# A change to a kernel

A Trainium2 kernel in raw Bass. Each change is traced through the code before it is run; then its result is given, and at the end why.

## The inputs

The reference program's inputs, by name, type and shape:

~~~text
x: float32 [8, 64, 512]
ctx_1024: float32 [8, 512, 512]
L0_xattn_Wg: float32 [512, 512]
L0_xattn_bg: float32 [512]
L0_xattn_Wo: float32 [512, 512]
L0_xattn_bo: float32 [512]
L0_attn_Wq: float32 [512, 512]
L0_attn_Wk: float32 [512, 512]
L0_attn_Wv: float32 [512, 512]
L0_attn_Wb: float32 [4, 512]
L0_attn_conv_q: float32 [512, 4]
L0_attn_conv_k: float32 [512, 4]
L0_attn_conv_v: float32 [512, 4]
L0_attn_fir_s: float32 [4, 128, 3]
L0_attn_fir_m: float32 [4, 128, 15]
L0_attn_fir_l: float32 [4, 128, 63]
L0_attn_gate_w: float32 [4, 5, 512]
L0_attn_gate_b: float32 [4, 5]
L0_attn_log_temp: float32 [4, 1]
L0_attn_eps_param: float32 [4, 1]
L0_attn_norm_w: float32 [128]
L0_attn_Wo: float32 [512, 512]
L0_ffn_gate_w: float32 [8, 512]
L0_ffn_gate_bias: float32 [8]
L0_ffn_w1: float32 [8, 512, 512]
L0_ffn_w3: float32 [8, 512, 512]
L0_ffn_w2: float32 [8, 512, 512]
L0_ffn_sw1: float32 [1024, 512]
L0_ffn_sw3: float32 [1024, 512]
L0_ffn_sw2: float32 [512, 1024]
~~~

## The kernel

This version passes the check below. Parts that the changes do not touch are left out, as marked.

~~~python
from contextlib import ExitStack
import numpy as np
import concourse.bass as bass
from concourse import mybir
P = 128
B, L, D = 8, 64, 512
TK = 512
H, DV = 4, 128
NT = B * L // P
PAIR = P // L
DC = D // P
NTOK = B * L
KS, KM, KL, KC = 3, 15, 63, 4
NE, NSH, FF = 8, 2, 512
NX = NE + NSH
FC = FF // P
# ... lines 17 to 21 left out
NPROB = 5
# ... lines 23 to 39 left out
TOPK = 2
GB = 2
MINB = NTOK * TOPK // P
MAXB = MINB + NE - 1
PEEL = GB + 1
# ... lines 45 to 47 left out
K_NUM = K_THR + NTOK // P
NCONST = K_NUM + MAXB
F32 = mybir.dt.float32
F32R = mybir.dt.float32r
I32 = mybir.dt.int32
ALU = mybir.AluOpType
# ... lines 54 to 60 stand in the diff
        def sem(name):
            return stack.enter_context(nc.semaphore(name))
        x = sb("x", [P, NT, D])
        xnT = sb("xnT", [P, DC, NTOK])
        early = sb("early", [P, 3, 2048])
        cols = sb("cols", [P, NCOL])
        rows = sb("rows", [P, NROW])
# ... lines 68 to 73 stand in the diff
            ring = sb("ring", [P, 4, 8192], held=before)
            part = sb("part", [P, 3, 4, 512], held=before)
        w1s, w3s, raw1, raw3, raw2, hTe = ([None, None] for _ in range(6))
        w1s[0] = sb("w1a", [P, 2, 2048], F32R)
        raw1[1] = sb("raw1b", [P, 2048])
        raw2[1] = sb("raw2b", [P, 2048])
        hTe[0] = sb("hTa", [P, FC, 512])
        w3s[0] = sb("w3a", [P, 2, 2048], F32R)
        raw3[1] = sb("raw3b", [P, 2048])
        w1s[1] = sb("w1b", [P, 2, 2048], F32R)
        w3s[1] = sb("w3b", [P, 2, 2048], F32R)
        xe = sb("xe", [P, 2, DC, 512], F32R)
        with ExitStack() as shared_only:
            hTe[1] = sb("hTb", [P, FC, 512], held=shared_only)
            sb("unused", [P, 2, 512], held=shared_only)
            spread_rows = sb("spread_rows", [P, 2, NTOK], F32R, held=shared_only)
        w2b = sb("w2b", [P, 2, 2048], F32R)
        w2s = [xe[:, :, :, :].rearrange("p i c n -> p i (c n)"), w2b[:, :, :]]
        xg = sb("xg", [P, 2, D])
        xgT = sb("xgT", [P, 2, 2, 512], F32R)
        hTs = sb("hTs", [P, 2, 2, 512], F32R)
        yout = sb("yout", [P, 2, D])
        masks = consts[:, 0:NMASK * P].rearrange("p (m n) -> p m n", n=P)
        halves = consts[:, K_HALF:K_HALF + NHALF * L].rearrange("p (m n) -> p m n", n=L)
        bank = [stack.enter_context(nc.psum_tensor(f"bank{i}", [P, 512], F32)) for i in range(8)]
# ... lines 99 to 121 left out
            return v.rearrange("p (t n) -> p t n", t=NT)
        def spread_half(which):
            return halves[:, which, :].unsqueeze(1).broadcast_to([P, NT, L])
        plane = [vP, kP, qP]
        sq2 = xnT[:, 0:2, :]
# ... lines 127 to 138 stand in the diff
        stacked = [v.rearrange("p g (b l) -> p g b l", b=B) for v in stack_f]
        def by_batch(v):
            return v.rearrange("p (b l) -> p b l", b=B)
        branch = [part[:, i] for i in range(3)]
        at = [0]
# ... lines 144 to 149 left out
        rs_in, rs_y, rs_a, rs_b = take(32), take(32), take(32), take(32)
# ... lines 151 to 163 left out
        hot = [take(NT * NE).rearrange("p (t n) -> p t n", t=NT) for _ in range(TOPK)]
# ... lines 165 to 167 left out
        slot = take(TOPK * NT).rearrange("p (k t) -> p k t", k=TOPK)
        gates = take(TOPK * NT).rearrange("p (k t) -> p k t", k=TOPK)
        owner = take(MAXB * NE).rearrange("p (j e) -> p j e", j=MAXB)
        expert4 = take(GB)
        expert = take(MAXB + GB)
        rw1, rw2 = (take(NT * NE).rearrange("p (t n) -> p t n", t=NT) for _ in range(2))
        rq = take(NT)
        ld_x = [sem(f"ld_x{t}") for t in range(NT)]
        ld_masks, ld_cols, ld_rows, ld_wg, ld_wox, ld_wqkv, ld_wod = (
            sem(n) for n in ("ld_masks", "ld_cols", "ld_rows", "ld_wg", "ld_wox", "ld_wqkv", "ld_wod"))
        ld_ctxT = [sem(f"ld_ctxT{t}") for t in range(NT)]
        ld_ctx = [sem(f"ld_ctx{t}") for t in range(NT)]
        ld_bg = sem("ld_bg")
        ld_w1, ld_w3, ld_w2 = ([sem(f"ld_w{n}_{i}") for i in range(2)] for n in (1, 3, 2))
        ld_raw = [ld_w1, ld_w3, ld_w2]
        ld_xg = [sem(f"ld_xg{i}") for i in range(2)]
# ... lines 184 to 189 stand in the diff
        ld_stack = [sem(f"ld_stack{h}") for h in range(H)]
        stored = sem("stored")
        dve_step, act_step, pool_step = sem("dve_step"), sem("act_step"), sem("pool_step")
        names = ("pow_wanted", "pow_done", "pool_consts", "xn_ready", "xT_done", "xnT_ready", "y_done", "yT_ready",
                 "s_done", "bias_ready", "exp_done", "pT_done", "pT_ready",
                 "oT_done", "oT_ready", "proj_done", "x1_done", "gate_done", "gate_read", "gate_exp_wanted",
                 "gate_exp_done", "qkv_done", "lag0_done", "conv_done", "silu_done", "sq_done", "sumsq_done",
                 "vt_done", "bv_ready", "cc_ready", "ct_done", "ct_ready", "kq_done", "kq_ready", "kk_done",
                 "mt_ready", "at_done", "at_ready", "tt1_ready", "t1_done", "t1_ready", "lt_ready", "yl_done",
                 "yl_ready", "zz_done", "t_upd", "tt_upd", "u_done", "u_ready", "o_done",
                 "bc_done", "weighted", "summed", "o_ready", "osq_ready", "osum_done", "m_done", "x2_done", "rout_done",
# ... lines 201 to 208 stand in the diff
            for_count[s.name] = for_count.get(s.name, 0) + 1
            ins.then_inc(s, 1)
            return for_count[s.name]
        def after(eng, ins, s):
            eng.wait_ge(s, signal(ins, s))
# ... lines 214 to 217 left out
        def expert_of(eng, j):
            return eng.value_load(expert_i[0:1, bass.ds(j, 1)], min_val=0, max_val=NE - 1)
        def first_of_last(eng):
            eng.wait_ge(S["expert_ready"], 1)
            return eng.value_load(expert_i[0:1, MAXB + GB - 1:], min_val=FIRST, max_val=MAXB - PEEL)
        block = stack.enter_context(nc.Block())
        @block.sync
        def _(sp):
            sp.dma_start(x[:, 0], x_in[0]).then_inc(ld_x[0], 16)
            sp.dma_start(consts[:], masks_in).then_inc(ld_masks, 16)
            for t in range(1, NT):
                sp.dma_start(x[:, t], x_in[t]).then_inc(ld_x[t], 16)
# ... lines 230 to 235 stand in the diff
                sp.dma_start(ring[:, t, 4096:8192], ctx_in[t]).then_inc(ld_ctx[t], 16)
                if t == 0:
                    sp.dma_start(wox, wox_in).then_inc(ld_wox, 16)
            sp.wait_ge(S["oT_done"], 1)
            sp.dma_start(ring[:, 0, 0:6144], wqkv_in).then_inc(ld_wqkv, 16)
            sp.dma_start(ring[:, 0, 6144:8192], wod_in).then_inc(ld_wod, 16)
            def build_stack(h):
                sp.wait_ge(S["silu_done"], h + 1)
                if h == 0:
                    sp.wait_ge(S["proj_done"], NT)
                if h >= 2:
                    sp.wait_ge(S["fir_done"], h - 1)
                for j in range(STK):
                    for g in range(STK):
                        sp.dma_start(stack_f[h % 2][CG * j:CG * (j + 1), g, j:NTOK],
                                     vP[CG * g:CG * (g + 1), h, 0:NTOK - j]).then_inc(ld_stack[h], 16)
            def load_firw(h):
                if h < 2:
                    sp.wait_ge(S["qkv_done"], 3 * H)
                sp.dma_start(flat[:, FIRN * (h % 2):FIRN * (h % 2 + 1)], firw_in[h]).then_inc(ld_firw[h], 16)
# ... lines 256 to 263 left out
            sp.wait_ge(S["fir_done"], H)
            sp.wait_ge(S["sumsq_done"], 2 * H)
            def load_shared(which, e):
                sp.dma_start(raws[which][e][:, :] if e else raws[which][e],
                             wffn_in[NE + e, :, 2048 * which:2048 * (which + 1)]).then_inc(ld_raw[which][e], 16)
            for e in range(NSH):
# ... lines 270 to 272 left out
            sp.wait_ge(S["m_done"], NT * H)
            load_shared(2, 1)
            last_group = first_of_last(sp)
            def load_piece(j, r, which, expert):
                src = wffn_in[bass.ds(expert, 1), :, 2048 * which:2048 * (which + 1)].rearrange("o p n -> (o p) n")
                dst = raws[which][r % 2]
                sp.dma_start(dst[:, :] if r % 2 else dst, src).then_inc(ld_raw[which][r % 2], 16)
            def load_rows(j, r):
                if not isinstance(j, int) or j >= 2:
                    sp.wait_ge(S["xg_done"], j - 1)
                at = j * P
                sp.dma_start(xg[:, r % 2, :], xs[at:at + P] if isinstance(j, int) else xs[bass.ds(at, P)]).then_inc(
                    ld_xg[r % 2], 16)
            def load_up(j, r):
                expert = expert_of(sp, j)
                for which in range(2):
                    sp.wait_ge(w_lo[which], NSH + j - 1)
                    load_piece(j, r, which, expert)
                if isinstance(j, int) and j == 0:
                    sp.wait_ge(placed, 16 * TOPK * NT)
                load_rows(j, r)
            def load_down(j, r):
                expert = expert_of(sp, j)
                if isinstance(j, int) and j < NSH:
                    sp.wait_ge(S["sd_done"], NT)
                else:
# ... lines 299 to 304 stand in the diff
            with sp.Fori(0, last_group, GB) as done:
                for r in (1, 2):
                    load_up(done + GB + r, r)
                    load_down(done + GB + r - 1, r - 1)
            load_down(last_group + GB, 0)
            for t in range(NT):
                sp.wait_ge(S["acc_done"], t + 1)
                sp.dma_start(out[t], x[:, t]).then_inc(stored, 16)
            sp.wait_ge(stored, 16 * NT)
        @block.gpsimd
        def _(pool):
# ... lines 316 to 325 left out
            for pair in range(2):
                for l in range(NLV):
                    for h in (2 * pair, 2 * pair + 1):
                        pool.wait_ge(S["mt_ready"], h + 1)
                        pool.tensor_tensor(by_tile(lts[l][:, h]), by_tile(mt[:, h]), spread_half(HF_L1 + 1 + l),
                                           ALU.mult).then_inc(S["lt_ready"], 1)
            for h in range(H):
                pool.wait_ge(S["weighted"], 4 * h + 2)
                after(pool, pool.tensor_tensor(branch[0][:, h], branch[0][:, h], branch[1][:, h], ALU.add), pool_step)
                pool.wait_ge(S["weighted"], 4 * h + 4)
                after(pool, pool.tensor_tensor(branch[2][:, h], branch[2][:, h], vP[:, h], ALU.add), pool_step)
                pool.tensor_tensor(branch[0][:, h], branch[0][:, h], branch[2][:, h], ALU.add).then_inc(S["summed"], 1)
            def power_heads(n, lo, hi):
                pool.wait_ge(S["pow_wanted"], n)
                y, v = (by_heads(r)[:, :, lo:hi] for r in (rs_y, rs_in))
                pool.tensor_tensor(y, v, half[:, 0:1].unsqueeze(2).broadcast_to([P, NT, hi - lo]),
                                   ALU.pow).then_inc(S["pow_done"], 1)
            power_heads(2 * NT + 2, 0, 2)
            power_heads(2 * NT + 3, 2, 3)
# ... lines 345 to 366 stand in the diff
                pe.wait_ge(S["xn_ready"], layer * NT + t + 1)
                if layer == 0 and t == 0:
                    pe.wait_ge(ld_masks, 16)
                if t >= 2:
                    pe.wait_ge(S["xnT_ready"], layer * NT + t - 1)
# ... lines 372 to 378 left out
            for t in range(NT):
# ... lines 380 to 382 left out
                for c in range(DC):
                    for e in range(DC):
                        last = pe.matmul(bank[2 + t % 2][:, c * P:(c + 1) * P], wgT[:, e, c * P:(c + 1) * P],
                                         xnT[:, e, t * P:(t + 1) * P], start=(e == 0), stop=(e == DC - 1))
# ... lines 387 to 398 left out
            def values(t):
# ... lines 400 to 409 left out
                else:
                    pe.wait_ge(S["o_kept"], t - 1)
# ... lines 412 to 416 left out
                last.then_inc(S["pv_done"], 1)
            def turn_values(t):
                pe.wait_ge(S["o_kept"], t + 1)
# ... lines 420 to 445 left out
            pe.wait_ge(S["o_kept"], NT)
# ... lines 447 to 449 left out
            def gate_logits():
                pe.wait_ge(S["x1_done"], NT)
                for t in range(NT):
                    for c in range(DC):
                        last = pe.matmul(bank[3][:, 24 * t:24 * (t + 1)], xnT[:, c, t * P:(t + 1) * P],
# ... lines 455 to 485 left out
            def fir_rounds(h, lo, hi):
                for m in range(lo, hi):
                    if m == 0:
                        pe.wait_ge(S["stack_ready"], (STK - 1) * (h + 1))
                        pe.wait_ge(ld_firw[h], 16)
                        pe.wait_ge(S["fir_kept"], h)
# ... lines 492 to 495 left out
                    if m == FW - 1:
                        last.then_inc(S["fir_done"], 1)
# ... lines 498 to 503 left out
            pe.wait_ge(S["ct_lo"], 1)
            def spread(dst, row):
                pick_row = ident_r[0:24, row:row + 1].broadcast_to([24, P])
                pe.wait_ge(S["identr_ready"], 1)
# ... lines 508 to 597 left out
            def between_second(step):
# ... lines 599 to 602 left out
                if step == 2:
                    pe.wait_ge(S["fir_kept"], H)
# ... lines 605 to 641 left out
            def route_logits(t):
# ... lines 643 to 646 left out
                last.then_inc(S["rout_done"], 1)
# ... lines 648 to 656 left out
            def use_piece(which, n, r):
                pe.wait_ge(w_lo[which], n + 1)
                return piece(which, r)
            def use_raw(n, r):
                pe.wait_ge(ld_w2[r % 2], loaded(n, r))
                return raw2[r % 2][:, :].rearrange("p (f n) -> p f n", f=FC)
            def shared_up(e, f):
                n = e * FC + f
                if n >= 2:
                    pe.wait_ge(S["prod_ready"], n - 1)
# ... lines 667 to 672 left out
            def shared_down(t):
                w = [use_raw(e, e) for e in range(NSH)]
                pe.wait_ge(S["prod_ready"], NSH * FC)
                ts = slice(t * P, (t + 1) * P)
                products(bank[4 + t][:, :], [(hTe[e][:, f, ts], w[e][:, f, :]) for e in range(NSH)
                                             for f in range(FC)]).then_inc(S["sd_done"], 1)
# ... lines 679 to 682 left out
            anyone = ones[:, 0:1].broadcast_to([P, P])
# ... lines 684 to 690 left out
            for f in range(FC):
# ... lines 692 to 704 left out
            def routed_up(j, r, which, name):
                w = use_piece(which, NSH + j, r)
                if which == 0:
                    pe.wait_ge(S["xg_lo"], j + 1)
                read = S[("fsilu_done", "prod_ready")[which]]
                if isinstance(j, int) and j < 2:
                    pe.wait_ge(read, NSH * FC)
                    pe.wait_ge(S["x3_done"], NT)
                else:
                    pe.wait_ge(read, NSH * FC + j - 1)
# ... lines 715 to 717 left out
            def turn(j, r):
                pe.wait_ge(S["prod_ready"], NSH * FC + j + 1)
                if not isinstance(j, int) or j >= 1:
                    pe.wait_ge(S["hT_lo"], j)
                for f in range(FC):
                    last = pe.transpose(bank[2][:, f * P:(f + 1) * P], hraw[:, r % 2, f * P:(f + 1) * P], ident)
                last.then_inc(S["hr_done"], 1)
            def routed_down(j, r):
                pe.wait_ge(w_lo[2], j + 1)
                w = piece(2, r)
                pe.wait_ge(S["hT_lo"], j + 1)
                if not isinstance(j, int) or j >= 2:
                    pe.wait_ge(S["y_kept"], j - 1)
                products(bank[3 + 4 * (r % 2)][:, :],
                         [(hTs[:, r % 2, hi, f * P:(f + 1) * P], w[:, wi, f, :]) for f in range(FC)
                          for hi, wi in ((0, 0), (0, 1), (1, 0))]).then_inc(S["ye_done"], 1)
# ... lines 734 to 742 left out
            last_group = first_of_last(pe)
            turn_rows(0, 0)
            for j in range(2):
                step(j, j)
            with pe.Fori(0, last_group, GB) as done:
                J = done + GB
                for r in (0, 1):
# ... lines 750 to 756 stand in the diff
                act.wait_ge(S["xT_done"], layer * NT + t + 1)
                if layer == 1:
                    act.wait_ge(S["y_done"], NT)
                if layer == 2:
                    act.wait_ge(S["qkv_done"], 3 * H)
                act.activation(xnT[:, :, t * P:(t + 1) * P], bank[t % 2][:, :].rearrange("p (c n) -> p c n", c=DC),
# ... lines 763 to 772 left out
            for t in range(NT):
# ... lines 774 to 776 left out
                if t >= 2:
                    act.wait_ge(S["pv_done"], t - 1)
                act.activation(probsT_b[:, t % 2, :], bank[7][:, :], ACT.Copy).then_inc(S["pT_ready"], 1)
                act.wait_ge(S["pv_done"], t + 1)
                act.wait_ge(S["rs_ready"], t + 1)
                if t >= 2:
                    act.wait_ge(S["oT_done"], t - 1)
# ... lines 784 to 789 stand in the diff
            def gate_exp(n):
                act.wait_ge(S["gate_exp_wanted"], n)
                if n == 1:
                    after(act, act.activation(itemp, rows[:, R_TEMP:R_TEMP + H], ACT.Exp, scale=-1.0), act_step)
                    act.activation(beta, lg[:, :, 20:24], ACT.Exp, scale=-1.0).then_inc(S["gate_exp_done"], 1)
# ... lines 795 to 821 left out
            def keep_fir(h):
                act.wait_ge(S["fir_done"], h + 1)
                act.activation(branch[2][:, h], bank[7][:, :], ACT.Copy).then_inc(S["fir_kept"], 1)
# ... lines 825 to 874 left out
            for t in range(NT):
# ... lines 876 to 878 left out
                act.activation(xe[:, 0, :, t * P:(t + 1) * P], xnT[:, :, t * P:(t + 1) * P],
# ... lines 880 to 882 left out
            def silu_of(n, b):
                act.wait_ge(S["h1_done"], n + 1)
                if not isinstance(n, int) or n >= 1:
                    act.wait_ge(S["prod_ready"], n)
# ... lines 887 to 889 left out
            for n in range(NSH * FC):
                silu_of(n, 2 * (n % 2))
            def high_routed(j, r, which):
                name = ("h1_done", "h3_done")[which]
                act.wait_ge(S[name], FC if isinstance(j, int) and j == 0 else NSH * FC + j - 1)
                high(which, NSH + j, r)
            def high_down(j, r):
                if isinstance(j, int) and j < 2:
                    act.wait_ge(S["h3_done"], NSH * FC)
                    if j:
                        act.wait_ge(S["sd_done"], NT)
                else:
                    act.wait_ge(S["ye_done"], j - 1)
                act.wait_ge(ld_w2[r % 2], loaded(NSH + j, r))
                raw = raw2[r % 2]
                act.activation(w2s[r % 2][:, 0, :], raw[:, :] if r % 2 else raw, ACT.Copy).then_inc(w_hi[2], 1)
            def keep_rows(j, r):
                act.wait_ge(S["xg_done"], j + 1)
                if not isinstance(j, int) or j >= 2:
                    act.wait_ge(S["h3_done"], NSH * FC + j - 1)
                act.activation(xgT[:, r % 2, 0, :], bank[6][:, :], ACT.Copy).then_inc(S["xg_hi"], 1)
            def turned(j, r):
                act.wait_ge(S["hr_done"], j + 1)
                if not isinstance(j, int) or j >= 2:
                    act.wait_ge(S["ye_done"], j - 1)
                act.activation(hTs[:, r % 2, 0, :], bank[2][:, :], ACT.Copy).then_inc(S["hT_hi"], 1)
            def keep_output(j, r):
                act.wait_ge(S["ye_done"], j + 1)
                if not isinstance(j, int) or j >= 2:
                    act.wait_ge(st_y[r % 2], (j - r % 2) * 8)
                act.activation(yout[:, r % 2, :], bank[3 + 4 * (r % 2)][:, :], ACT.Copy).then_inc(S["y_kept"], 1)
            def store_output(j, r):
                act.wait_ge(S["y_kept"], j + 1)
                at = j * P
                act.dma_start(ys[at:at + P] if isinstance(j, int) else ys[bass.ds(at, P)], yout[:, r % 2, :]).then_inc(
                    st_y[r % 2], 16)
            def step(j, r, more=True):
# ... lines 927 to 930 left out
                if not isinstance(j, int) or j >= 2:
                    store_output(j - 2, r - 2)
                silu_of(NSH * FC + j, 4 * (r % 2))
# ... lines 934 to 940 left out
            last_group = first_of_last(act)
# ... lines 942 to 946 left out
            with act.Fori(0, last_group, GB) as done:
                J = done + GB
                for r in (0, 1):
                    step(J + r, r)
            step(last_group + GB, 0, more=False)
# ... lines 952 to 958 stand in the diff
            def do(ins):
                after(dve, ins, dve_step)
            def rsqrt(dst, lo, width):
                a, b, v, y = (r[:, lo:lo + width] for r in (rs_a, rs_b, rs_in, rs_y))
                pow_count[0] += 1
                dve.wait_ge(S["pow_done"], pow_count[0])
                do(dve.tensor_tensor(a, v, y, ALU.mult))
                do(dve.tensor_tensor(b, a, y, ALU.mult))
                do(dve.tensor_scalar(a, b, -0.5, 1.5, ALU.mult, ALU.add))
                do(dve.tensor_tensor(dst, a, y, ALU.mult))
            def begin_norm(t):
                do(dve.bn_stats(stats[:, t, :], x[:, t, :]))
                do(dve.bn_aggr(mv[:, t, :], stats[:, t, :]))
                dve.tensor_scalar(rs_in[:, t:t + 1], mv[:, t, 1:2], 1e-5, None, ALU.add).then_inc(S["pow_wanted"], 1)
            def end_norm(layer, t):
                rsqrt(rq[:, t:t + 1], t, 1)
                if layer >= 1:
                    dve.wait_ge(S["xT_done"], (layer - 1) * NT + t + 1)
                dve.tensor_scalar(xn[:, t, :], x[:, t, :], mv[:, t, 0:1], rq[:, t:t + 1], ALU.subtract,
                                  ALU.mult).then_inc(S["xn_ready"], 1)
# ... lines 979 to 986 left out
            for t in range(NT):
                after(dve, dve.tensor_tensor_reduce(out=bgprod, in0=xn[:, t, :], in1=bgrow, scale=1.0, scalar=0.0,
                                                    op0=ALU.mult, op1=ALU.add, accum_out=c0s[:, t:t + 1]),
                      S["c0_ready"])
            dve.wait_ge(ld_masks, 16)
            dve.tensor_copy(ident_r[:], ident[:, 0:24]).then_inc(S["identr_ready"], 1)
# ... lines 993 to 997 left out
            for t in range(NT):
                dve.wait_ge(S["xn_ready"], NT)
                do(dve.tensor_tensor(x[:, t, :], x[:, t, :], rows[:, R_BO:R_BO + D], ALU.add))
            def score_bias(t):
                dve.wait_ge(S["s_done"], t + 1)
                do(dve.tensor_reduce(mx[:, t:t + 1], bank[5 + t % 2][:, :], AX, ALU.max))
                do(dve.tensor_tensor(mc[:, t:t + 1], mx[:, t:t + 1], c0s[:, t:t + 1], ALU.add))
                dve.tensor_tensor(nb[:, t:t + 1], c0s[:, t:t + 1], mc[:, t:t + 1],
                                  ALU.subtract).then_inc(S["bias_ready"], 1)
            def add_projection(t):
                dve.wait_ge(S["proj_done"], t + 1)
                after(dve, dve.tensor_tensor(x[:, t, :], x[:, t, :], bank[2 + t % 2][:, :], ALU.add), S["x1_done"])
                begin_norm(t)
            def normalise(t):
                dve.wait_ge(S["exp_done"], t + 1)
                dve.reciprocal(rsm[:, t:t + 1], sm[:, t:t + 1]).then_inc(S["rs_ready"], 1)
# ... lines 1014 to 1032 left out
            def over_tokens(ap, n):
                return ap.unsqueeze(1).broadcast_to([P, NT, n])
            gth = gt.rearrange("p t (h n) -> p (t h) n", h=H)
            spreadm = gtm.unsqueeze(2).broadcast_to([P, NT * H, NPROB])
# ... lines 1037 to 1040 left out
            def gating_2():
                dve.wait_ge(S["gate_exp_done"], 1)
                do(dve.tensor_scalar(beta, beta, 1.0, None, ALU.add))
                do(dve.reciprocal(beta, beta))
                do(dve.tensor_tensor(gt, lg[:, :, 0:20], over_tokens(rows[:, R_GB:R_GB + 20], 20), ALU.add))
                for t in range(NT):
                    g3 = gt[:, t, :].rearrange("p (h n) -> p h n", h=H)
                    do(dve.tensor_tensor(g3, g3, itemp.unsqueeze(2).broadcast_to([P, H, NPROB]), ALU.mult))
# ... lines 1049 to 1061 left out
            for h in range(H):
                dve.wait_ge(ld_wod, 16)
                dve.tensor_scalar(wod[:, h, :], wod[:, h, :], cols[:, C_NORM:C_NORM + 1], None,
                                  ALU.mult).then_inc(S["wod_scaled"], 1)
# ... lines 1066 to 1068 left out
            def fir_taps(lo, hi):
                for n in range(lo, hi):
# ... lines 1071 to 1076 left out
                    if lag:
                        dve.wait_ge(S["fir_taps"], n - H + 1)
                        ins = lagged(branch[medium][:, h], vP[:, h], cols[:, w:w + 1], lag)
                    else:
                        ins = dve.tensor_scalar(branch[medium][:, h], vP[:, h], cols[:, w:w + 1], None, ALU.mult)
                    ins.then_inc(S["fir_taps"], 1)
            def clear_heads(h):
                dve.wait_ge(ld_stack[h], 16 * STK * STK)
                for j in range(1, STK):
                    heads = stack_f[h % 2][CG * j:CG * (j + 1)].rearrange("p g (b l) -> p (g b) l", b=B)
                    dve.memset(heads[:, :, 0:j], 0.0).then_inc(S["stack_ready"], 1)
            for g in range(3 * H):
                j, h = g // H, g % H
                dve.wait_ge(S["lag0_done"], g + 1)
                for lag in range(1, KC):
                    w = C_CONV + (j * H + h) * KC + KC - 1 - lag
                    ins = lagged(plane[j][:, h], bank[5 + g % 3][:, :], cols[:, w:w + 1], lag)
                    if lag < KC - 1:
                        do(ins)
                    else:
                        ins.then_inc(S["conv_done"], 1)
# ... lines 1098 to 1107 left out
            for h in range(H):
                dve.wait_ge(S["vt_done"], h + 1)
                dve.tensor_tensor(bv[:, h].rearrange("p (t n) -> p t n", t=NT),
                                  bank[h % 2][:, :].rearrange("p (t n) -> p t n", t=NT),
                                  beta[:, :, h:h + 1].broadcast_to([P, NT, P]), ALU.mult).then_inc(S["bv_ready"], 1)
# ... lines 1113 to 1117 left out
            for t in range(NT):
                do(dve.tensor_tensor(cc[:, t, 20:24], beta[:, t, :], ktr3[:, t, 0:H], ALU.mult))
                do(dve.tensor_copy(cc[:, t, 0:20], gt[:, t, :]))
                ins = dve.tensor_tensor(cc[:, t, 3:20:NPROB], gt[:, t, 3:20:NPROB], ktr3[:, t, H:2 * H], ALU.mult)
                if t < NT - 1:
                    do(ins)
                else:
                    ins.then_inc(S["cc_ready"], 1)
            for h in range(H):
                if h == 0:
                    dve.wait_ge(S["ct_ready"], 1)
                    dve.tensor_tensor(ct[:, 1, :], bank[3][0:24, :], ct[:, 0, :].bitcast(F32),
                                      ALU.subtract).then_inc(S["ct_lo"], 1)
                dve.wait_ge(S["kq_done"], h + 1)
                dve.tensor_tensor(kbP[:, h], kP[:, h], bank[5 + h % 2][:, :], ALU.mult).then_inc(S["kq_ready"], 1)
            for h in range(H):
                dve.wait_ge(S["kk_done"], h + 1)
                for t in range(NT):
                    s = slice(t * L, (t + 1) * L)
                    ins = dve.scalar_tensor_tensor(out=mt[:, h, s], in0=bank[h][:, s],
# ... lines 1138 to 1143 left out
            for h in range(H):
                dve.wait_ge(S["kq_done"], H + h + 1)
                dve.tensor_tensor(qP[:, h], qP[:, h], bank[5 + h % 2][:, :], ALU.mult).then_inc(S["kq_ready"], 1)
            fir_taps(4 * H, 6 * H)
            for h in range(H):
                dve.wait_ge(S["at_done"], h + 1)
                for t in range(NT):
                    s = slice(t * P, (t + 1) * P)
                    ins = dve.scalar_tensor_tensor(out=att[:, h, s], in0=bank[4 + h % 3][:, s],
# ... lines 1153 to 1156 left out
                    else:
                        ins.then_inc(S["at_ready"], 1)
# ... lines 1159 to 1170 left out
            dve.wait_ge(S["fir_taps"], (KS + KM) * H)
            def weigh(step):
                for k in (2 * step, 2 * step + 1):
                    h = k // 4
                    dst = (branch[0], branch[1], branch[2], vP)[k % 4][:, h]
                    if k % 4 == 2:
                        dve.wait_ge(S["fir_kept"], h + 1)
                    dve.wait_ge(S["bc_done"], k + 1)
                    dve.tensor_tensor(dst, dst, bank[4 + k % 2][:, :], ALU.mult).then_inc(S["weighted"], 1)
            def add_attended(h, b):
                dve.wait_ge(S["summed"], h + 1)
                dve.wait_ge(S["o_done"], h + 1)
                dve.tensor_tensor(branch[0][:, h], branch[0][:, h], bank[b][:, :], ALU.add).then_inc(S["o_ready"], 1)
            def mean_square(lo, hi, b):
                dve.wait_ge(S["osum_done"], hi)
                v = by_heads(rs_in)[:, :, lo:hi]
                after(dve, dve.tensor_scalar(v, by_heads(bank[b])[:, :, lo:hi], 1.0 / DV, 1e-5, ALU.mult, ALU.add),
# ... lines 1188 to 1195 left out
            def low(which, n, r):
                dve.wait_ge(w_hi[which], n + 1)
                split, raw = splits[which][r % 2], raws[which][r % 2]
                dve.tensor_tensor(split[:, 1, :], raw[:, :] if r % 2 else raw, split[:, 0, :].bitcast(F32),
                                  ALU.subtract).then_inc(w_lo[which], 1)
            def head_rsqrt(lo, hi):
                a, b, v, y, o = (by_heads(r)[:, :, lo:hi] for r in (rs_a, rs_b, rs_in, rs_y, orr))
                pow_count[0] += 1
                dve.wait_ge(S["pow_done"], pow_count[0])
                do(dve.tensor_tensor(a, v, y, ALU.mult))
                do(dve.tensor_tensor(b, a, y, ALU.mult))
                do(dve.tensor_scalar(a, b, -0.5, 1.5, ALU.mult, ALU.add))
                do(dve.tensor_tensor(o, a, y, ALU.mult))
            def add_projected(h, t):
# ... lines 1210 to 1213 left out
                dve.scalar_tensor_tensor(out=x[:, t, :], in0=bank[n % 4][:, :], scalar=orr[:, H * t + h:H * t + h + 1],
                                         in1=x[:, t, :], op0=ALU.mult, op1=ALU.add).then_inc(S["x2_done"], 1)
# ... lines 1216 to 1239 left out
            for t in range(NT):
                ts = slice(t * P, (t + 1) * P)
                dve.wait_ge(S["xr_hi"], t + 1)
                dve.tensor_tensor(xe[:, 1, :, ts], xnT[:, :, ts], xe[:, 0, :, ts].bitcast(F32),
                                  ALU.subtract).then_inc(S["xr_lo"], 1)
            dve.wait_ge(S["rout_done"], NT)
            after(dve, dve.tensor_copy(rl, bank[4][:, 0:NT * NE].rearrange("p (t n) -> p t n", t=NT)), S["rout_read"])
            do(dve.tensor_reduce(mx, rl, AX, ALU.max))
            def per_tile(ap):
                return ap.unsqueeze(2).broadcast_to([P, NT, NE])
            after(dve, dve.tensor_tensor(rl, rl, per_tile(mx), ALU.subtract), S["rexp_wanted"])
            for e in range(NE):
                do(dve.memset(prio[:, e:e + 1], float(NE - e)))
            dve.wait_ge(S["rexp_done"], 1)
            do(dve.tensor_reduce(sm, rl, AX, ALU.add))
            do(dve.reciprocal(rsm, sm))
            do(dve.tensor_tensor(rl, rl, per_tile(rsm), ALU.mult))
            do(dve.tensor_tensor(rw1, rl, over_tokens(rows[:, R_RB:R_RB + NE], NE), ALU.add))
            for k in range(TOPK):
                do(dve.tensor_reduce(mx, rw1, AX, ALU.max))
                do(dve.tensor_tensor(rw2, rw1, per_tile(mx), ALU.is_equal))
                do(dve.tensor_tensor(rw2, rw2, over_tokens(prio, NE), ALU.mult))
                do(dve.tensor_reduce(mx, rw2, AX, ALU.max))
                do(dve.tensor_tensor(hot[k], rw2, per_tile(mx), ALU.is_equal))
                if k == 0:
                    do(dve.scalar_tensor_tensor(out=rw1, in0=hot[k], scalar=-1e30, in1=rw1, op0=ALU.mult, op1=ALU.add))
            after(dve, dve.tensor_tensor(sel, hot[0], hot[1], ALU.add), S["sel_ready"])
            def product(dst, n, b):
                dve.wait_ge(S["fsilu_done"], n + 1)
                dve.wait_ge(S["h3_done"], n + 1)
                dve.tensor_tensor(dst, sil, bank[b][:, :], ALU.mult).then_inc(S["prod_ready"], 1)
            def shared_hidden(n):
                product(hTe[n // FC][:, n % FC, :], n, 2 * (n % 2) + 1)
            shared_hidden(0)
# ... lines 1274 to 1279 stand in the diff
            dve.wait_ge(S["pos_done"], 1)
            do(dve.tensor_copy(cnt, bank[5][:, NE * NT:NE * (NT + 1)]))
            thr = consts[:, K_THR:K_THR + NT].unsqueeze(1).broadcast_to([P, NE, NT])
            do(dve.tensor_tensor(over, cnt.unsqueeze(2).broadcast_to([P, NE, NT]), thr, ALU.is_gt))
            do(dve.tensor_reduce(nblk, over, AX, ALU.add))
            do(dve.tensor_copy(end, nblk))
            for e in range(1, NE):
                do(dve.tensor_tensor(end[:, e:e + 1], end[:, e:e + 1], end[:, e - 1:e], ALU.add))
            do(dve.tensor_tensor(start_b, end, nblk, ALU.subtract))
            do(dve.scalar_tensor_tensor(out=base, in0=over_tokens(start_b, NE), scalar=float(P),
                                        in1=bank[5][:, 0:NE * NT].rearrange("p (t n) -> p t n", t=NT),
                                        op0=ALU.mult, op1=ALU.add))
            for k in range(TOPK):
                do(dve.tensor_tensor(rw1, hot[k], base, ALU.mult))
                do(dve.tensor_reduce(slot[:, k, :], rw1, AX, ALU.add))
            dve.tensor_copy(slot_i[:], slot.rearrange("p k t -> p (k t)")).then_inc(S["slot_ready"], 1)
            nums = consts[:, K_NUM:K_NUM + MAXB]
            do(dve.tensor_tensor(owner, end.unsqueeze(1).broadcast_to([P, MAXB, NE]),
                                 nums.unsqueeze(2).broadcast_to([P, MAXB, NE]), ALU.is_le))
            do(dve.tensor_reduce(expert[:, 0:MAXB], owner, AX, ALU.add))
            do(dve.tensor_scalar(expert[:, 0:MAXB], expert[:, 0:MAXB], float(NE - 1), None, ALU.min))
            firsts = nums[:, FIRST + PEEL:MAXB:GB]
            more = (MAXB - FIRST - PEEL) // GB
            groups = owner[:, 0, 0:more]
            do(dve.tensor_tensor(groups, end[:, NE - 1:NE].broadcast_to([P, more]), firsts, ALU.is_gt))
            do(dve.tensor_reduce(expert4[:, 0:1], groups, AX, ALU.add))
# ... lines 1306 to 1311 stand in the diff
                shared_hidden(n)
            def low_routed(j, r, which):
                low(which, NSH + j, r)
            def low_down(j, r):
                dve.wait_ge(w_hi[2], j + 1)
                split, raw = w2s[r % 2], raw2[r % 2]
                dve.tensor_tensor(split[:, 1, :], raw[:, :] if r % 2 else raw, split[:, 0, :].bitcast(F32),
                                  ALU.subtract).then_inc(w_lo[2], 1)
            def turned(j, r):
                dve.wait_ge(S["hT_hi"], j + 1)
                dve.tensor_tensor(hTs[:, r % 2, 1, :], bank[2][:, :], hTs[:, r % 2, 0, :].bitcast(F32),
                                  ALU.subtract).then_inc(S["hT_lo"], 1)
# ... lines 1324 to 1327 left out
            def step(j, r, more=True):
# ... lines 1329 to 1333 left out
                if not isinstance(j, int) or j >= 2:
                    dve.wait_ge(S["hr_done"], j - 1)
                product(hraw[:, r % 2, :], NSH * FC + j, 1 + 4 * (r % 2))
                low_down(j, r)
                if more:
                    low_routed(j + 1, r + 1, 1)
            low_routed(0, 0, 0)
            low_routed(0, 0, 1)
# ... lines 1342 to 1347 stand in the diff
                step(j, j)
            with dve.Fori(0, last_group, GB) as done:
                J = done + GB
                for r in (0, 1):
                    step(J + r, r)
            step(last_group + GB, 0, more=False)
            turned(last_group + GB, 0)
            dve.wait_ge(S["x3_done"], NT)
            for t in range(NT):
                dve.wait_ge(ld_yg[t], 16 * TOPK)
# ... lines 1358 to 1367 stand in the diff
    a = {k: np.asarray(v) for k, v in inputs.items()}
    def chunks(w):
        return w.reshape(-1, P, w.shape[1]).transpose(1, 0, 2).reshape(P, -1)
    ctx = a["ctx_1024"]
    by_tile = ctx.reshape(NT, PAIR, TK // P, P, D).transpose(0, 3, 1, 2, 4).reshape(NT, P, -1)
    byT = ctx.transpose(0, 2, 1).reshape(NT, PAIR, DC, P, TK).transpose(0, 3, 1, 2, 4).reshape(NT, P, -1)
    fir = np.concatenate([a["L0_attn_fir_s"], a["L0_attn_fir_m"]], axis=2).transpose(1, 0, 2)
    firw = np.zeros((H, STK, CG, STK, FW, CG), np.float32)
    f = a["L0_attn_fir_l"].reshape(H, STK, CG, KL)
# ... lines 1377 to 1379 left out
    conv = np.stack([a[f"L0_attn_conv_{s}"].reshape(H, P, KC) for s in "vkq"]).transpose(2, 0, 1, 3)
    wgate = np.concatenate([a["L0_attn_gate_w"].reshape(H * NPROB, D), a["L0_attn_Wb"]]).T
    cols = np.concatenate([conv.reshape(P, -1), fir.reshape(P, -1), a["L0_attn_norm_w"].reshape(P, 1),
                           chunks(wgate), chunks(a["L0_ffn_gate_w"].T)], axis=1)
    row = np.concatenate([a["L0_xattn_bo"], a["L0_attn_gate_b"].ravel(), a["L0_attn_log_temp"].ravel(),
                          a["L0_attn_eps_param"].ravel(), a["L0_ffn_gate_bias"]])
    w1 = list(a["L0_ffn_w1"]) + list(a["L0_ffn_sw1"].reshape(NSH, FF, D))
    w3 = list(a["L0_ffn_w3"]) + list(a["L0_ffn_sw3"].reshape(NSH, FF, D))
    w2 = list(a["L0_ffn_w2"]) + list(a["L0_ffn_sw2"].reshape(D, NSH, FF).transpose(1, 0, 2))
    i, j = np.meshgrid(np.arange(P), np.arange(P), indexing="ij")
    same = i // L == j // L
    merge = [(i // (2 * m) == j // (2 * m)) & (i // m % 2 == 0) & (j // m % 2 == 1) for m in (1,) + LEVELS]
    masks = np.stack([i == j, same & (i <= j), i < j], axis=1).reshape(P, -1)
# ... lines 1393 to 1398 stand in the diff
        "ctxT_in": byT,
        "wg_in": chunks(a["L0_xattn_Wg"].T).reshape(P, DC, D),
        "wox_in": chunks(a["L0_xattn_Wo"]).reshape(P, DC, D),
        "wqkv_in": np.concatenate([chunks(a[f"L0_attn_W{s}"].T) for s in "vkq"], axis=1),
        "wod_in": chunks(a["L0_attn_Wo"].T),
        "wffn_in": np.stack([np.concatenate([chunks(p.T), chunks(q.T), chunks(r.T)], axis=1)
                             for p, q, r in zip(w1, w3, w2)]),
        "cols_in": cols,
        "rows_in": np.broadcast_to(row, (P, NROW)),
        "masks_in": masks,
# ... lines 1409 to 1419 stand in the diff
    return r.results[0]["out"].reshape(B, L, D)
~~~

## The check

Each version is built for the chip and then run in the instruction-level simulator with its race detector on. The run must end, and the outputs must be finite and agree with the reference within bounds. A version can fail by a data race, a semaphore race, a deadlock, NaN or inf, wrong values, a read of memory that it has not written, or a refusal by the build. The simulator fills memory that was never written with NaN and refuses most reads of bytes that still belong to an earlier tile.

## Change 1, to the kernel above

~~~diff
--- before.py
+++ after.py
@@ -54,7 +54,7 @@
 ACT = mybir.ActivationFunctionType
 AX = mybir.AxisListType.X
 def perceiver_block(nc, x_in, ctx_in, ctxT_in, wg_in, wox_in, wqkv_in, wod_in, wffn_in, cols_in, rows_in,
-                    masks_in, bg_in, zeros_in, firw_in, xs, ys, out):
+                    masks_in, bg_in, zeros_in, firw_in, tickets_in, info0_in, iota_in, xs, ys, info, out):
     with ExitStack() as stack:
         def sb(name, shape, dt=F32, held=stack):
             return held.enter_context(nc.sbuf_tensor(name, shape, dt))
@@ -68,6 +68,9 @@
         consts = sb("consts", [P, NCONST])
         small = sb("small", [P, 1330])
         slot_i = sb("slot_i", [P, TOPK * NT], I32)
+        slot_g = sb("slot_g", [P, TOPK * NT], I32)
+        tickets = sb("tickets", [P, TOPK * NT, 2])
+        late = sb("late", [P, 2, 2])
         ident_r = sb("ident_r", [P, 24], F32R)
         expert_i = sb("expert_i", [P, MAXB + GB], I32)
         with ExitStack() as before:
@@ -127,12 +130,13 @@
         yy = flat[:, 30720:31744].rearrange("p (h n) -> p h n", h=H)
         ct = spread_rows[0:24]
         sil = rows[:, R_BO:R_BO + D]
+        iota, picks = xnT[:, 0, :], xnT[:, 1:3, :]
         raw1[0], raw3[0], raw2[0] = (early[:, i, :] for i in range(3))
         raws = [raw1, raw3, raw2]
         splits = [w1s, w3s, w2s]
         hraw = hTe[0][:, 0:2, :]
         def yg(i):
-            return hTe[i // FC][:, i % FC, :]
+            return (raw1, raw3)[i // NT][1][:, 512 * (i % NT):512 * (i % NT + 1)]
         firw = [flat[:, FIRN * i:FIRN * (i + 1)].rearrange("p (g m n) -> p g m n", g=STK, m=FW) for i in range(2)]
         eflat = early[:, :, :].rearrange("p i n -> p (i n)")
         stack_f = [eflat[:, 2048 * i:2048 * (i + 1)].rearrange("p (g n) -> p g n", g=STK) for i in range(2)]
@@ -184,6 +188,7 @@
         st_y = [sem(f"st_y{i}") for i in range(2)]
         ld_yg = [sem(f"ld_yg{t}") for t in range(NT)]
         zeroed, placed = sem("zeroed"), sem("placed")
+        ld_tickets, ld_late, ld_iota = sem("ld_tickets"), sem("ld_late"), sem("ld_iota")
         w_hi = [sem(f"w_hi{i}") for i in range(3)]
         w_lo = [sem(f"w_lo{i}") for i in range(3)]
         ld_firw = [sem(f"ld_firw{h}") for h in range(H)]
@@ -201,8 +206,8 @@
                  "rout_read", "rexp_wanted", "rexp_done", "h1_done", "h3_done", "fsilu_done", "wod_scaled",
                  "xr_hi", "xr_lo", "sel_ready", "pos_done", "expert_ready", "slot_ready",
                  "prod_ready", "sd_done", "xg_done", "xg_hi", "xg_lo", "x3_done", "rows_stored",
-                 "hr_done", "hT_hi", "hT_lo", "ye_done", "y_kept", "acc_done", "c0_ready", "identr_ready",
-                 "rs_ready", "pv_done", "o_kept", "ct_lo", "fir_taps", "fir_done", "fir_kept", "stack_ready")
+                 "hr_done", "hT_hi", "hT_lo", "ye_done", "y_kept", "picked", "acc_done", "c0_ready", "identr_ready",
+                 "rs_ready", "gather_ready", "late_ready", "pv_done", "o_kept", "ct_lo", "fir_taps", "fir_done", "fir_kept", "stack_ready")
         S = {n: sem(n) for n in names}
         for_count = {}
         def signal(ins, s):
@@ -230,6 +235,7 @@
             sp.dma_start(wgT, wg_in).then_inc(ld_wg, 16)
             sp.dma_start(cols[:], cols_in).then_inc(ld_cols, 16)
             sp.dma_start(rows[:], rows_in).then_inc(ld_rows, 16)
+            sp.dma_start(tickets[:], tickets_in).then_inc(ld_tickets, 16)
             sp.dma_start(bgrow, bg_in).then_inc(ld_bg, 16)
             for t in range(NT):
                 sp.dma_start(ring[:, t, 0:4096], ctxT_in[t]).then_inc(ld_ctxT[t], 16)
@@ -299,6 +305,11 @@
                     sp.wait_ge(w_lo[2], j - 1)
                 load_piece(j, r, 2, expert)
             load_up(0, 0)
+            sp.wait_ge(S["rout_done"], NT)
+            sp.dma_start(iota, iota_in).then_inc(ld_iota, 16)
+            sp.wait_ge(placed, 32 * TOPK * NT)
+            for i in range(2):
+                sp.dma_start(late[:, i, :], info[bass.ds((last_group + (GB - 1 + i)) * P, P)]).then_inc(ld_late, 16)
             for j in range(2):
                 load_up(j + 1, j + 1)
                 load_down(j, j)
@@ -345,22 +356,27 @@
             power_heads(2 * NT + 4, 3, 4)
             for t in range(NT):
                 power(2 * NT + 5 + t, t, 1)
-            pool.wait_ge(zeroed, 32)
+            pool.wait_ge(zeroed, 48)
             pool.wait_ge(S["slot_ready"], 1)
             for k in range(TOPK):
                 for t in range(NT):
                     i = k * NT + t
                     pool.indirect_dma_start(xs, bass.IndirectOffsetOnAxis(slot_i[:, i:i + 1], 0), xn[:, t, :],
                                             None).then_inc(placed, 16)
+            for i in range(TOPK * NT):
+                pool.indirect_dma_start(info, bass.IndirectOffsetOnAxis(slot_i[:, i:i + 1], 0), tickets[:, i, :],
+                                        None).then_inc(placed, 16)
             last_group = first_of_last(pool)
+            pool.wait_ge(S["gather_ready"], 1)
             for p in range(2):
-                pool.wait_ge(st_y[p], last_group * 8 + 16 * (GB - p))
+                pool.wait_ge(st_y[p], last_group * 8 + 16 * (1 - p))
+                pool.wait_ge(w_lo[p], last_group + (NSH + GB))
             after(pool, pool.tensor_tensor(rs_y[:, 0:1], half[:, 0:1], half[:, 0:1], ALU.mult), S["rows_stored"])
             for t in range(NT):
                 for k in range(TOPK):
                     i = k * NT + t
                     pool.indirect_dma_start(yg(i), None, ys,
-                                            bass.IndirectOffsetOnAxis(slot_i[:, i:i + 1], 0)).then_inc(ld_yg[t], 16)
+                                            bass.IndirectOffsetOnAxis(slot_g[:, i:i + 1], 0)).then_inc(ld_yg[t], 16)
         @block.tensor
         def _(pe):
             def transpose_tile(layer, t):
@@ -750,7 +766,21 @@
                     step(J + r, r)
             step(last_group + GB, 0, more=False)
             turn(last_group + GB, 0)
+            def pick(t):
+                pe.matmul(bank[(4, 5, 6, 0)[t]][:, :], picks[:, 0, t * P:(t + 1) * P], yout[:, 1, :],
+                          start=True, stop=False)
+            pe.wait_ge(S["late_ready"], 2)
+            pe.wait_ge(S["y_kept"], last_group + GB)
+            pe.wait_ge(S["prod_ready"], last_group + (NSH * FC + GB + 1))
+            for t in range(2):
+                pick(t)
             routed_down(last_group + GB, 0)
+            for t in range(2, NT):
+                pick(t)
+            pe.wait_ge(S["y_kept"], last_group + (GB + 1))
+            for t in range(NT):
+                pe.matmul(bank[(4, 5, 6, 0)[t]][:, :], picks[:, 1, t * P:(t + 1) * P], yout[:, 0, :],
+                          start=False, stop=True).then_inc(S["picked"], 1)
         @block.scalar
         def _(act):
             def store_xnT(layer, t):
@@ -784,6 +814,7 @@
                 act.activation(o_b[:, t % 2, :], bank[t % 2][:, :], ACT.Copy,
                                scale=rsm[:, t:t + 1]).then_inc(S["o_kept"], 1)
             act.dma_start(xs[0:MAXB * P], zeros_in).then_inc(zeroed, 16)
+            act.dma_start(info[0:MAXB * P], info0_in).then_inc(zeroed, 16)
             act.dma_start(ys[MINB * P:], zeros_in[0:(MAXB + GB - MINB) * P]).then_inc(zeroed, 16)
             for t in range(NT):
                 store_xnT(1, t)
@@ -952,7 +983,6 @@
             turned(last_group + GB, 0)
             for r in (-1, 0):
                 keep_output(last_group + GB + r, r)
-                store_output(last_group + GB + r, r)
         @block.vector
         def _(dve):
             pow_count = [0]
@@ -1274,6 +1304,8 @@
             for k in range(TOPK):
                 do(dve.tensor_tensor(rw1, hot[k], rl, ALU.mult))
                 do(dve.tensor_reduce(gates[:, k, :], rw1, AX, ALU.add))
+            dve.wait_ge(ld_tickets, 16)
+            do(dve.tensor_copy(tickets[:, :, 1], gates.rearrange("p k t -> p (k t)")))
             shared_hidden(1)
             low(0, 1, 1)
             low(1, 1, 1)
@@ -1306,6 +1338,12 @@
             do(dve.tensor_scalar(expert[:, MAXB:], expert4[:, 0:1].broadcast_to([P, GB]), float(GB), float(FIRST),
                                  ALU.mult, ALU.add))
             after(dve, dve.tensor_copy(expert_i[:], expert), S["expert_ready"])
+            flat_slot, zero_row = slot.rearrange("p k t -> p (k t)"), float(MAXB * P)
+            do(dve.tensor_scalar(rq[:, 0:1], expert[:, MAXB:MAXB + 1], float(GB - 1), float(P), ALU.add, ALU.mult))
+            do(dve.tensor_scalar(rs_a[:, 0:TOPK * NT], flat_slot, rq[:, 0:1], None, ALU.is_lt))
+            do(dve.scalar_tensor_tensor(out=rs_b[:, 0:TOPK * NT], in0=flat_slot, scalar=-zero_row,
+                                        in1=rs_a[:, 0:TOPK * NT], op0=ALU.add, op1=ALU.mult))
+            dve.tensor_scalar(slot_g[:], rs_b[:, 0:TOPK * NT], zero_row, None, ALU.add).then_inc(S["gather_ready"], 1)
             shared_hidden(2)
             shared_hidden(3)
             for n in range(FC, 2 * FC):
@@ -1342,6 +1380,12 @@
             for t in range(NT):
                 dve.wait_ge(S["sd_done"], t + 1)
                 dve.tensor_tensor(x[:, t, :], x[:, t, :], bank[4 + t][:, :], ALU.add).then_inc(S["x3_done"], 1)
+                if t == NT - 2:
+                    dve.wait_ge(ld_iota, 16)
+                    dve.wait_ge(ld_late, 32)
+                    for i in range(2):
+                        dve.tensor_scalar(picks[:, i, :], iota, late[:, i, 0:1], late[:, i, 1:2], ALU.is_equal,
+                                          ALU.mult).then_inc(S["late_ready"], 1)
             rows_low(0, 0)
             last_group = first_of_last(dve)
             for j in range(2):
@@ -1358,10 +1402,10 @@
                 for k in range(TOPK):
                     ins = dve.scalar_tensor_tensor(out=x[:, t, :], in0=yg(k * NT + t), scalar=gates[:, k, t:t + 1],
                                                    in1=x[:, t, :], op0=ALU.mult, op1=ALU.add)
-                    if k == 0:
-                        do(ins)
-                    else:
-                        ins.then_inc(S["acc_done"], 1)
+                    do(ins)
+                dve.wait_ge(S["picked"], t + 1)
+                dve.tensor_tensor(x[:, t, :], x[:, t, :], bank[(4, 5, 6, 0)[t]][:, :],
+                                  ALU.add).then_inc(S["acc_done"], 1)
 def kernel(**inputs):
     import concourse.bacc as bacc
     from concourse.bass_utils import run_bass_kernel_spmd
@@ -1393,6 +1437,8 @@
     halves = np.stack([m[:L, :L] for m in [i == j, same & (i < j)] + merge], axis=1).reshape(L, -1)
     masks = np.concatenate([masks, np.concatenate([halves] * PAIR), np.broadcast_to(P * np.arange(NT), (P, NT)),
                             np.broadcast_to(np.arange(MAXB), (P, MAXB))], axis=1).astype(np.float32)
+    tickets = np.zeros((P, TOPK, NT, 2), np.float32)
+    tickets[:, :, :, 0] = np.arange(P)[:, None, None] + P * np.arange(NT)
     arrays = {
         "x_in": a["x"].reshape(NT, P, D),
         "ctx_in": by_tile,
@@ -1409,11 +1455,15 @@
         "bg_in": np.broadcast_to(a["L0_xattn_bg"], (P, D)),
         "zeros_in": np.zeros((MAXB * P, D), np.float32),
         "firw_in": firw.reshape(H, P, FIRN),
+        "tickets_in": tickets.reshape(P, TOPK * NT, 2),
+        "info0_in": np.tile(np.array([-1.0, 0.0], np.float32), (MAXB * P, 1)),
+        "iota_in": np.broadcast_to(np.arange(NTOK, dtype=np.float32), (P, NTOK)),
     }
     arrays = {k: np.ascontiguousarray(v) for k, v in arrays.items()}
     nc = bacc.Bacc("TRN2", target_bir_lowering=False, num_devices=1)
     args = [nc.dram_tensor(k, v.shape, mybir.dt.from_np(v.dtype), kind="ExternalInput").ap() for k, v in arrays.items()]
     args += [nc.dram_tensor(n, ((MAXB + GB) * P, D), F32).ap() for n in ("xs", "ys")]
+    args.append(nc.dram_tensor("info", (MAXB * P, 2), F32).ap())
     args.append(nc.dram_tensor("out", (NT, P, D), F32, kind="ExternalOutput").ap())
     perceiver_block(nc, *args)
     r = run_bass_kernel_spmd(nc, [arrays], core_ids=[0])
~~~

### Trace

1. The diff, in order.
 - The signature gains `tickets_in, info0_in, iota_in, info`.
 - SBUF gains `slot_g` (32 bytes a partition), `tickets` (64) and `late` (16).
 - `iota, picks` alias `xnT[:, 0]` and `xnT[:, 1:3]`. `yg` moves from `hTe` to `raw1[1]` and `raw3[1]`.
 - New semaphores: `ld_tickets, ld_late, ld_iota, picked, gather_ready, late_ready`.
 - sync loads tickets, then iota and two `late` rows after `load_up(0, 0)`.
 - gpsimd: `zeroed` wait 32 to 48, eight more scatters on `placed`, new `st_y` and `w_lo` waits, gather by `slot_g`.
 - tensor: `pick` matmuls into banks 4, 5, 6, 0.
 - scalar: `info` initialised, last two stores dropped.
 - vector: tickets copy, `slot_g` arithmetic, picks, final adds.
 - host: three new arrays and an `info` DRAM tensor of (1920, 2).

2. Numbers. NT=4, TOPK=2, MINB=8, MAXB=15, PEEL=3. With g = `last_group`, blocks 0, 1, then 2..g+1, then g+2 are run. The pairing by parity needs g even. `max_val=MAXB-PEEL` gives g ≤ 12.

3. Do the `late` rows stay in bounds? `(last_group + (GB - 1 + i)) * P` is rows of block g+1 and g+2. At g=12, i=1 it is 14·128=1792, ending at 1920, the size of `info`. In bounds. Every row was written by `info0_in`, so no row is unwritten.

4. Does the pick use the right block? `late[:, 0]` is block g+1, odd. `keep_output(g+1, -1)` writes `yout[:, 1]`, since -1%2=1. `picks[:, 0]` multiplies `yout[:, 1, :]`. `late[:, 1]` is g+2 and pairs with `yout[:, 0]`. The parities match. Padding slots hold id -1 and gate 0, so `is_equal` never hits them. The matmul contracts slots and gives tokens by D, as needed.

5. Does the gather cover the rest? The bound in `slot_g` is (g+1)·128. Slots below it keep (slot-1920)+1920. Others become 1920. `ys` has 17·128=2176 rows and `zeros_in` covers rows 1024 to 2175, so row 1920 is zero. `store_output(j - 2, r - 2)` in steps 2..g+2 stores blocks 0..g. The two halves partition the slots.

6. Counts on `st_y`. Even blocks 0..g make g/2+1 stores, 8g+16; the wait for p=0 is 8g+16. Odd blocks 1..g-1 make g/2 stores, 8g; the wait for p=1 is 8g. `keep_output(g+2, 0)` waits (g+2)·8, also met. Removing the last two stores starves nothing printed.

7. Is `raw1[1]` free when the gather writes it? The wait is `w_lo[p]` ≥ g+4. Block j raises `w_lo` to NSH+j+1, so block g+1, the last odd one, gives g+4. The earlier scalar-engine read precedes through `w_hi`. Block g+2 uses parity 0. Closed by `pool.wait_ge(w_lo[p], last_group + (NSH + GB))`.

8. PSUM banks for the picks. Block g+2 has r=0: banks 0 and 1, rows in 6, turn in 2, output in 3. Banks 4 and 5 belonged to block g+1. The wait `prod_ready` ≥ 8+g+3 is the product of block g+2, behind its silu, which read bank 0. `routed_up` waited `xg_lo`, after which bank 6 is free. `start=True` on the first pick and `start=False` on the second leave one group per bank, with only bank 3 written between. The Trainium skill page on PSUM ties accumulation to bits cleared per bank; no other group clears these.

9. Tensor reads of `yout`. `y_kept` ≥ g+2 means blocks 0..g+1 are kept; g+3 means the last is too. Both values match the reads after them. `picked` is one per t and the vector engine waits t+1 before the bank read.

10. The vector engine's `tickets` copy waits `ld_tickets` 16 and is finished by `do` before `slot_ready` is raised later on that engine, so the scatter sees ids and gates. `zeroed` has three DMAs and a wait of 48, the full sum, so no partial count matters there.

11. Overlay on `xnT`. The iota load follows `rout_done` and `placed`, and `slot_ready` lies after the printed `xr_lo` reads in vector order. Picks are written after `sd_done` reached 3, so after the shared work. The operands of `shared_up` are in left-out lines; not judged.

12. Deadlock? sync waits `placed` 256 before `load_up(1, 1)`. gpsimd needs only `zeroed` and `slot_ready` for it, both raised before the vector engine reaches `ld_late`. No cycle shows.

13. What does `placed` mean now? Eight scatters to `xs` each `.then_inc(placed, 16)`, total 128. With nothing between, the new loop issues eight scatters to `info`, each also `.then_inc(placed, 16)`, total 256. In `load_up(0, 0)` the unchanged line is `sp.wait_ge(placed, 16 * TOPK * NT)`, a wait for 128, followed by `load_rows`, which reads `xs[0:128]`. Before the change 128 was the complete total; now it is an intermediate value.

14. Can `info` increments meet that wait? Example: seven `xs` scatters land (112), the eighth has one engine outstanding (127), and the first `info` scatter's early engine posts one: 128. sync then loads `xs` while a row is still unwritten. The Trainium skill's DMA page describes this case: two DMAs in flight on one semaphore can satisfy a wait for the first with the second's early completions, and one queue does not order completion. Nothing on gpsimd separates the loops; the next wait is `first_of_last(pool)`, after both. `placed` ≥ 256 on sync comes after `load_up(0, 0)`, so it does not protect it.

15. The other shared semaphores: `ld_late` is waited at 32, `ld_yg[t]` at 32, both complete totals. Only `placed` has a partial wait.

16. Ranking. The arithmetic, bounds, banks and reuse close. The fault is the 128 wait on `placed`, which is present on every schedule as an ambiguous count; the stale `xs` read it permits depends on timing. A detector of semaphore races should name it when that wait is met, before any value is wrong. The forecast is a semaphore race, with some doubt whether the simulator treats one gpsimd queue as ordered.

Verdict before the run: it fails with a semaphore race (chance of passing: 22 in 100).

### Result

The version failed with a semaphore race.

~~~text
SemaphoreRace: SP (I-192) waits for semaphore $135 placed >= 128, which can be met by Pool (I-553) (incremented it to 16), Pool (I-556) (incremented it to 32), Pool (I-559) (incremented it to 48), Pool (I-562) (incremented it to 64), Pool (I-565) (incremented it to 80), Pool (I-568) (incremented it to 96), Pool (I-571) (incremented it to 112), Pool (I-574) (incremented it to 128) and also by Pool (I-577) (incremented it to 144), Pool (I-580) (incremented it to 160), Pool (I-583) (incremented it to 176), Pool (I-586) (incremented it to 192), Pool (I-589) (incremented it to 208), Pool (I-592) (incremented it to 224), Pool (I-595) (incremented it to 240), Pool (I-598) (incremented it to 256): on hardware the wait may pass after either.
~~~

## Trying a fix

Steps 13 and 14 found this: SP's I-192 is the 128 wait in `load_up(0, 0)`, I-553 to I-574 are the `xs` scatters, I-577 to I-598 the `info` scatters. The `info` scatters need their own semaphore, which leaves the two loops free to overlap.

~~~diff
--- before.py
+++ after.py
@@ -188,5 +188,5 @@
         st_y = [sem(f"st_y{i}") for i in range(2)]
         ld_yg = [sem(f"ld_yg{t}") for t in range(NT)]
-        zeroed, placed = sem("zeroed"), sem("placed")
+        zeroed, placed, noted = sem("zeroed"), sem("placed"), sem("noted")
         ld_tickets, ld_late, ld_iota = sem("ld_tickets"), sem("ld_late"), sem("ld_iota")
         w_hi = [sem(f"w_hi{i}") for i in range(3)]
@@ -308,5 +308,5 @@
             sp.wait_ge(S["rout_done"], NT)
             sp.dma_start(iota, iota_in).then_inc(ld_iota, 16)
-            sp.wait_ge(placed, 32 * TOPK * NT)
+            sp.wait_ge(noted, 16 * TOPK * NT)
             for i in range(2):
                 sp.dma_start(late[:, i, :], info[bass.ds((last_group + (GB - 1 + i)) * P, P)]).then_inc(ld_late, 16)
@@ -366,5 +366,5 @@
             for i in range(TOPK * NT):
                 pool.indirect_dma_start(info, bass.IndirectOffsetOnAxis(slot_i[:, i:i + 1], 0), tickets[:, i, :],
-                                        None).then_inc(placed, 16)
+                                        None).then_inc(noted, 16)
             last_group = first_of_last(pool)
             pool.wait_ge(S["gather_ready"], 1)
~~~

`placed` ends at 128 again and `noted` ends at 128, so both sync waits ask for the complete total of one set of scatters. No increment remains beyond either wait, and the `late` loads still follow every `info` write. The patch adds one semaphore and no new order between engines. What remains is a second fault hidden by the first, likeliest in the reuse of `xnT` or of the banks, where some readers are left out. Chance of passing: 83 in 100.

The patched version passed the check.

The run confirms that, with the `info` scatters on `noted`, the check finds no race and no second fault; the patched version was not run on a chip. The patch cures the fault: each of the two sync waits asks for the whole total of one set of scatters. The two scatter loops can still overlap, and the price is one semaphore. The reuse of `xnT` and the banks, which the forecast doubted, passed.

## Why change 1 failed

The rule: a wait on a count must not be reachable through an increment that it did not mean, unless that increment is ordered after the wait or after the increments that it counts. Before the change only the scatters to `xs` raised `placed`, so the wait in `load_up` for block 0 asked for its complete total and no later increment could stand in for a missing one.

A chip could be harmed: the Trainium skill's DMA page says completions of a later DMA in flight on the same semaphore can fill the count of an earlier one, and that one queue does not order completion. The load of `xg` could then take rows of `xs` not yet placed (not run).

The trace in hindsight. Steps 13 and 14 decided it, and the message confirms their counts. Step 8 is false in "with only bank 3 written between": between a bank's two picks, the picks of the other tiles also write their own banks; each bank still holds one group, so its conclusion stands. Step 15 is false in "Only `placed` has a partial wait": `keep_output` also waits for intermediate values of `st_y`, which are safe because the scalar engine issues that block's own store, the next to raise the semaphore, after the wait. Step 11 is false in "so after the shared work": `sd_done` at 3 leaves one of the four `shared_down` calls open, but that one reads `hTe` and `raw2`, not `xnT`. Step 11 also rested on left-out lines and said so; steps 8 and 12 also leaned on lines not all printed. The result settles step 16's doubt: the simulator does not take one gpsimd queue to order these completions.

To carry over. When an added instruction raises an existing semaphore, look up every wait on that semaphore: a wait can become ambiguous unless each new increment that it does not mean is ordered after it, or after the increments that it counts.
